# A change to a kernel

A Trainium2 kernel in Tile for eight cores. Each change is traced through the code before it is run; then its result is given, and at the end why.

## The inputs

From the reference program:

~~~python
kernel_name = 'mk_xattn_ffn_d2_seqx_r4_a006cb'
~~~

The reference program's inputs, by name, type and shape, before any split over the cores:

~~~text
x: bfloat16 [4, 512, 512]
ctx_1024: bfloat16 [4, 512, 256]
fside_BxSx2_0: bfloat16 [4, 512, 2]
L0_xattn_Wq: bfloat16 [128, 256]
L0_xattn_bq: bfloat16 [128]
L0_xattn_Wk: bfloat16 [128, 256]
L0_xattn_bk: bfloat16 [128]
L0_ffn_gate_w: bfloat16 [8, 512]
L0_ffn_gate_proj: bfloat16 [8, 352, 512]
L0_ffn_up_proj: bfloat16 [8, 352, 512]
L0_ffn_down_proj: bfloat16 [8, 512, 352]
L1_xattn_Wq: bfloat16 [512, 512]
L1_xattn_Wkv: bfloat16 [256, 1024]
L1_xattn_Wout: bfloat16 [512, 512]
L1_xattn_bout: bfloat16 [512]
L1_ffn_Wg: bfloat16 [1408, 512]
L1_ffn_Wu: bfloat16 [1408, 512]
L1_ffn_Wd: bfloat16 [512, 1408]
L1_ffn_Wr: bfloat16 [8, 512]
L1_ffn_Ag: bfloat16 [8, 16, 512]
L1_ffn_Bg: bfloat16 [8, 1408, 16]
L1_ffn_Au: bfloat16 [8, 16, 512]
L1_ffn_Bu: bfloat16 [8, 1408, 16]
L1_ffn_Ad: bfloat16 [8, 16, 1408]
L1_ffn_Bd: bfloat16 [8, 512, 16]
~~~

## The kernel

This version passes the check below. Parts that the changes do not touch are left out, as marked.

~~~python
import numpy as np
import concourse.bass as bass
from concourse import mybir
BF = mybir.dt.bfloat16
FH = mybir.dt.float16
F32 = mybir.dt.float32
U32 = mybir.dt.uint32
A = mybir.AluOpType
AF = mybir.ActivationFunctionType
X = mybir.AxisListType.X
EPS = 1e-5
CORES = [list(range(8))]
FO = (0, 128, 224)
def input_shard_spec():
    return {
        "x": (("core_a", "core_b"), "hbm", None),
        "ctx_1024": (("core_a", "core_b"), None, None),
        "fside_BxSx2_0": (("core_a", "core_b"), None, None),
    }
def _const_table():
    f = 10000.0 ** (-np.arange(4, dtype=np.float64) / 4)
    fk = np.tile(np.concatenate([f, f]), (128, 1))
    iota8 = np.tile(np.arange(8), (128, 1))
    rows = (np.arange(128) >= 32).astype(np.float32)[:, None]
    return np.concatenate([fk, iota8, rows, np.eye(128)], axis=1).astype(np.float32)
def _slot_table():
    slots = np.tile(np.arange(128) - 1000.0, (128, 1))
    before = np.triu(np.ones((128, 128)), 1)
    return np.concatenate([slots, before], axis=1).astype(np.float16)
def kernel(tc, ins, outs):
    nc = tc.nc
    V, S, G, T, D = nc.vector, nc.scalar, nc.gpsimd, nc.tensor, nc.sync
    from contextlib import ExitStack
    es = ExitStack()
    with es:
        cst = es.enter_context(tc.sbuf_pool(name="cst", bufs=1))
        wrk = es.enter_context(tc.sbuf_pool(name="wrk", bufs=2))
        ps = es.enter_context(tc.psum_pool(name="ps", bufs=1))
        es0 = ExitStack()
        w0w = es0.enter_context(tc.sbuf_pool(name="w0w", bufs=1))
        def ct(shape, dt, name):
            return cst.tile(shape, dt, name=name)
        PB = {"s": 3, "gu": 2, "acc": 1, "aacc": 1, "av": 1}
        def bank(tag, name, shape=None, dt=F32):
            return ps.tile(shape or [128, 512], dt, name=name, tag=tag, bufs=PB[tag])
        RB = {"pe": 6, "rp": 2, "l12": 2, "l3": 2, "l4": 2}
        def r1k(name, tag, dt=FH, shape=None):
            return wrk.tile(shape or [128, 512], dt, name=name, tag=tag, bufs=RB[tag])
        TB = {"lT12": 4, "lT3": 2, "lT4": 4}
        ET = mybir.EngineType
# ... lines 51 to 60 left out
        slots, before = tab2[:, 0:128], tab2[:, 128:256]
# ... lines 62 to 69 left out
        S.dma_start(out=bqk[:, 0:1], in_=ins["L0_xattn_bq"].rearrange("(p o) -> p o", o=1))
        S.dma_start(out=bqk[:, 1:2], in_=ins["L0_xattn_bk"].rearrange("(p o) -> p o", o=1))
        S.dma_start(out=xt[0][:], in_=ins["x"][0, 0:128, :])
        S.dma_start(out=xt[1][:], in_=ins["x"][0, 128:256, :])
        S.dma_start(out=tab[:], in_=tab_d[:, :])
        S.dma_start(out=tab2[:], in_=tab2_d[:, :])
        S.dma_start(out=pos[:, 0:4, :], in_=ins["fside_BxSx2_0"][0].rearrange("(j p) c -> p j c", p=128))
        S.activation(out=warm[:], in_=mhalf[:], func=AF.Exp)
        D.dma_start(out=ctxT[:], in_=ins["ctx_1024"][0], transpose=True)
        D.dma_start(out=wk0[:], in_=ins["L0_xattn_Wk"][:, :], transpose=True)
# ... lines 80 to 91 left out
        wkv = wrk.tile([128, 2, 1024], BF, name="wkv", tag="wkvo", bufs=1)
# ... lines 93 to 101 left out
        bnat = [
            cst.tile([128, 8, 176], BF, name="bgn"),
            cst.tile([128, 8, 176], BF, name="bun"),
            cst.tile([128, 8, 64], BF, name="bdn"),
        ]
        for c in range(4):
            r = slice(c * 704, (c + 1) * 704)
            q = slice(c * 1024, (c + 1) * 1024)
            gT.append(w0w.tile([128, 4, 704], BF, name=f"gT{c}"))
            uT.append(w0w.tile([128, 4, 704], BF, name=f"uT{c}"))
            d01.append(w0w.tile([128, 2, 1024], BF, name=f"d01_{c}"))
            d2.append(w0w.tile([128, 1, 1024], BF, name=f"d2_{c}"))
# ... lines 114 to 121 left out
        D.dma_start(out=bnat[0][:], in_=ins["L1_ffn_Bg"].rearrange("e (p a) r -> p e (a r)", a=11))
        D.dma_start(out=bnat[1][:], in_=ins["L1_ffn_Bu"].rearrange("e (p a) r -> p e (a r)", a=11))
        D.dma_start(out=bnat[2][:], in_=ins["L1_ffn_Bd"].rearrange("e (p a) r -> p e (a r)", a=4))
        identH = ct([128, 128], FH, "identH")
        identB = ct([128, 128], BF, "identB")
        ang = ct([128, 2, 6, 8], F32, "ang")
        kk1 = ct([128, 2, 6, 8], F32, "kk1")
        sc = ct([128, 2, 6, 8], F32, "sc")
        C16 = ct([128, 6, 8, 2], F32, "C16")
        nS8 = ct([128, 6, 8], F32, "nS8")
        S8 = sc[:, 1]
        def rope_angles():
            V.tensor_tensor(
                out=ang[:, 1].rearrange("p j (c h) -> p j c h", c=2),
                in0=pos[:].unsqueeze(3).to_broadcast([128, 6, 2, 4]),
                in1=fk[:].unsqueeze(1).to_broadcast([128, 6, 2, 4]),
                op=A.mult,
            )
            V.tensor_scalar_add(ang[:, 0], ang[:, 1], float(np.pi / 2))
            MAGIC = 12582912.0
            V.tensor_scalar(
                out=kk1[:], in0=ang[:], scalar1=float(1 / (2 * np.pi)), scalar2=MAGIC, op0=A.mult, op1=A.add
            )
            V.tensor_scalar(
                out=kk1[:], in0=kk1[:], scalar1=MAGIC, scalar2=float(-2 * np.pi), op0=A.subtract, op1=A.mult
            )
            V.tensor_tensor(out=kk1[:], in0=kk1[:], in1=ang[:], op=A.add)
        def rope_tables():
            S.activation(out=sc[:], in_=kk1[:], func=AF.Sin)
            G.tensor_copy(C16[:], sc[:, 0].unsqueeze(3).to_broadcast([128, 6, 8, 2]))
            G.tensor_scalar(out=nS8[:], in0=sc[:, 1], scalar1=-1.0, scalar2=None, op0=A.mult)
        def ln_sums(src, nm):
            st = wrk.tile([128, 6], F32, name="st_" + nm, tag="st_" + nm, bufs=1)
            V.bn_stats(out=st[:], in_=src)
            return st
        def ln_stats(src, nm, st=None):
            st = st or ln_sums(src, nm)
            mv = wrk.tile([128, 2], F32, name="mv_" + nm, tag="mv_" + nm, bufs=1)
            ve = wrk.tile([128, 1], F32, name="ve_" + nm, tag="ve_" + nm, bufs=1)
            rs = wrk.tile([128, 1], F32, name="rs_" + nm, tag="rs_" + nm, bufs=1)
            V.bn_aggr(out=mv[:], in_=st[:])
            V.tensor_scalar_add(ve[:], mv[:, 1:2], EPS)
            G.tensor_tensor(out=rs[:], in0=ve[:], in1=mhalf[:], op=A.pow)
            return mv, rs
        def ln_apply(src, dst, stats):
            mv, rs = stats
            V.tensor_scalar(out=dst, in0=src, scalar1=mv[:, 0:1], scalar2=rs[:], op0=A.subtract, op1=A.mult)
        def layernorm(src, dst, nm):
            ln_apply(src, dst, ln_stats(src, nm))
        def top2(lg, nm):
            t8 = wrk.tile([128, 8], F32, name="t8" + nm, tag="t8" + nm[0])
            ix = wrk.tile([128, 8], U32, name="ix" + nm, tag="ix" + nm[0])
            ixf = wrk.tile([128, 2], F32, name="ixf" + nm, tag="ixf" + nm[0])
            oh = wrk.tile([128, 2, 8], F32, name="oh" + nm, tag="oh" + nm[0])
            V.max(out=t8[:], in_=lg)
            V.max_index(out=ix[:], in_max=t8[:], in_values=lg)
            V.tensor_copy(ixf[:], ix[:, 0:2])
            for s in range(2):
                V.tensor_scalar(out=oh[:, s, :], in0=iota8, scalar1=ixf[:, s : s + 1], scalar2=None, op0=A.is_equal)
            return t8, oh
        def transposed(src, nm, tag, eng, ltag):
            p = bank(tag, "tp" + nm, [128, 4, 128], FH)
            for k in range(4):
                T.transpose(p[:, k, :], src[:, k * 128 : (k + 1) * 128], identH[:])
            dst = wrk.tile([128, 4, 128], FH, name="lT" + nm, tag=ltag, bufs=TB[ltag])
            if eng is S:
                S.copy(dst[:], p[:])
            else:
                V.tensor_copy(dst[:], p[:])
            return dst
        gates = {}
        def gate_act(pg, F, tanh, key):
            g = gates[key] = wrk.tile([128, 2, 128], FH, name="ga", tag="ga", bufs=6)
            S.activation(
                out=g[:, 0:F], in_=pg[:, 0, 0:F], func=AF.Tanh if tanh else AF.Silu, scale=0.5 if tanh else 1.0
            )
        def gate_mul(pg, F, tanh, key):
            g = gates.pop(key)
            if tanh:
                V.scalar_tensor_tensor(
                    out=g[:, 0:F], in0=g[:, 0:F], scalar=1.0, in1=pg[:, 0, 0:F], op0=A.add, op1=A.mult
                )
            return g
        xr = [ct([128, 512], F32, f"xr{t}") for t in range(2)]
        l2T = []
        TANH = {(1, 0): False, (1, 1): False}
        CAP = 128
        marks, keys, tws = [], [], []
        selT = ct([128, 2, 8, 128], FH, "selT")
        flag0 = ct([1, 1], U32, "flag0")
        def select(kh, t, e4):
            es_ = slice(4 * e4, 4 * e4 + 4)
            V.tensor_tensor(
                out=selb[:, 0, t, es_],
                in0=slots.unsqueeze(1).to_broadcast([128, 4, 128]),
                in1=kh[:, es_].unsqueeze(2).to_broadcast([128, 4, 128]),
                op=A.is_equal,
            )
        def route0(t):
            p = bank("gu", "rt", [128, 8])
            for k in range(4):
                T.matmul(p[:], lhsT=l2T[t][:, k, :], rhs=rwT[:, k, 0:8], start=k == 0, stop=k == 3)
            yield
            lg = wrk.tile([128, 8], F32, name="lg", tag="lg")
            V.tensor_copy(lg[:], p[:])
            t8, oh = top2(lg[:], f"r{t}")
            m = wrk.tile([128, 8], FH, name="m", tag="m")
            marks.append(m)
            V.tensor_tensor(out=m[:], in0=oh[:, 0, :], in1=oh[:, 1, :], op=A.add)
            yield
            p = bank("gu", "sl", [128, 8])
            T.matmul(p[:], lhsT=before, rhs=m[:], start=True, stop=t == 0)
            if t:
                T.matmul(p[:], lhsT=one[:].to_broadcast([128, 128]), rhs=marks[0][:], start=False, stop=True)
                pc = bank("gu", "cn", [1, 8])
                for i in range(2):
                    T.matmul(pc[:], lhsT=one[:], rhs=marks[i][:], start=i == 0, stop=i == 1)
            yield
            kf = wrk.tile([128, 8], F32, name="kf", tag="kf")
            kh = wrk.tile([128, 8], FH, name="kh", tag="kh")
            keys.append(kf)
            V.scalar_tensor_tensor(out=kh[:], in0=m[:], scalar=-1000.0, in1=p[:], op0=A.mult, op1=A.add)
            select(kh, t, 0)
            yield
            select(kh, t, 1)
            if t:
                cmax = wrk.tile([1, 1], F32, name="cmax", tag="cmax")
                V.tensor_reduce(out=cmax[:], in_=pc[:], axis=X, op=A.max)
                V.tensor_scalar(out=flag0[:], in0=cmax[:], scalar1=float(CAP), scalar2=None, op0=A.is_gt)
            yield
            V.tensor_copy(kf[:], kh[:])
            w2 = wrk.tile([128, 2], F32, name="w2", tag="w2")
            ee = wrk.tile([128, 1], F32, name="ee", tag="ee")
            V.tensor_tensor(out=ee[:], in0=t8[:, 0:1], in1=t8[:, 1:2], op=A.subtract)
            S.activation(out=ee[:], in_=ee[:], func=AF.Tanh, scale=0.5)
            yield
            for k, sg in ((0, 0.5), (1, -0.5)):
                V.tensor_scalar(out=w2[:, k : k + 1], in0=ee[:], scalar1=sg, scalar2=0.5, op0=A.mult, op1=A.add)
            tw = wrk.tile([128, 8], F32, name="tw", tag="tw")
            twh = wrk.tile([128, 8], FH, name="twh", tag="twh")
            tws.append(tw)
            V.tensor_scalar(out=tw[:], in0=oh[:, 0, :], scalar1=w2[:, 0:1], scalar2=None, op0=A.mult)
            V.scalar_tensor_tensor(out=tw[:], in0=oh[:, 1, :], scalar=w2[:, 1:2], in1=tw[:], op0=A.mult, op1=A.add)
            V.tensor_copy(twh[:], tw[:])
            G.tensor_tensor(
                out=selb[:, 1, t],
                in0=selb[:, 0, t],
                in1=twh[:].unsqueeze(2).to_broadcast([128, 8, 128]),
                op=A.mult,
            )
            yield
        def slots_T(t):
            p = bank("gu", "selp", [128, 8, 128], FH)
            for e in range(8):
                T.transpose(p[:, e, :], selb[:, 1, t, e, :], identH[:])
            (S.copy if t else V.tensor_copy)(selT[:, t], p[:])
        def dispatch(e4):
            for d in range(4):
                p = bank("gu" if e4 or d == 3 else "s", "xg")
                for t in range(2):
                    T.matmul(
                        p[:],
                        lhsT=l2[t][:, d * 128 : (d + 1) * 128],
                        rhs=selb[:, 0, t, 4 * e4 : 4 * e4 + 4, :].rearrange("p e s -> p (e s)"),
                        start=t == 0,
                        stop=t == 1,
                    )
                (S.copy if d % 2 else V.tensor_copy)(
                    xg[:, 4 * e4 : 4 * e4 + 4, d, :], p[:].rearrange("p (e s) -> p e s", e=4)
                )
                yield
        def overflow():
            f = nc.values_load(flag0[0:1, 0:1], engines=(ET.PE, ET.DVE, ET.Activation))
            with tc.If(f > 0):
                for e in range(8):
                    sl = r1k("osl", "pe", FH, [128, 2, 2, 128])
                    for t in range(2):
                        k2 = wrk.tile([128, 1], F32, name="k2", tag="k2")
                        V.tensor_scalar_add(k2[:], keys[t][:, e : e + 1], -float(CAP))
                        V.tensor_scalar(out=sl[:, 0, t], in0=slots, scalar1=k2[:], scalar2=None, op0=A.is_equal)
                        V.tensor_scalar(
                            out=sl[:, 1, t], in0=sl[:, 0, t], scalar1=tws[t][:, e : e + 1], scalar2=None, op0=A.mult
                        )
                    p = bank("gu", "ox", [128, 4, 128])
                    for d in range(4):
                        for t in range(2):
                            T.matmul(
                                p[:, d, :],
                                lhsT=l2[t][:, d * 128 : (d + 1) * 128],
                                rhs=sl[:, 0, t],
                                start=t == 0,
                                stop=t == 1,
                            )
                    xe = r1k("oxe", "pe", FH, [128, 4, 128])
                    V.tensor_copy(xe[:], p[:])
                    p = bank("gu", "oT", [128, 2, 128], FH)
                    for t in range(2):
                        T.transpose(p[:, t, :], sl[:, 1, t], identH[:])
                    slT = r1k("oslT", "pe", FH, [128, 2, 128])
                    V.tensor_copy(slT[:], p[:])
                    y = bank("acc", "oy")
                    for c in range(3):
                        f0 = (e % 2) * 352 + FO[c]
                        pg = bank("gu", "ogu", [128, 2, 128])
                        for gi, w in ((0, gT), (1, uT)):
                            for d in range(4):
                                T.matmul(
                                    pg[:, gi, :],
                                    lhsT=w[e // 2][:, d, f0 : f0 + 128],
                                    rhs=xe[:, d, :],
                                    start=d == 0,
                                    stop=d == 3,
                                )
                        g = r1k("og", "pe", BF, [128, 2, 128])
                        S.activation(out=g[:, 0], in_=pg[:, 0], func=AF.Silu)
                        V.scalar_tensor_tensor(
                            out=g[:, 1], in0=pg[:, 1], scalar=rowm if c == 2 else 1.0, in1=g[:, 0], op0=A.mult, op1=A.mult
                        )
                        T.matmul(y[:], lhsT=g[:, 1], rhs=down_w(e, c), start=c == 0, stop=c == 2)
                    ye = r1k("oye", "pe", BF)
                    V.tensor_copy(ye[:], y[:])
                    for t in range(2):
                        y = bank("gu", "oo")
                        T.matmul(y[:], lhsT=slT[:, t], rhs=ye[:], start=True, stop=True)
                        V.tensor_tensor(out=xr[t][:], in0=y[:], in1=xr[t][:], op=A.add)
        Kx = ct([128, 8, 512], FH, "Kx")
        Vx = ct([128, 4, 32, 17], BF, "Vx")
        Qz = []
        krx = [ct([128, 32, 32], FH, f"krx{j}") for j in range(2)]
        qrx = [ct([128, 32, 32], FH, f"qrx{t}") for t in range(2)]
        def rope_steps(p, j, dst):
            ra = r1k("ra", "rp")
            rb = r1k("rb", "rp")
            V.tensor_tensor(
                out=ra[:].rearrange("p (h d) -> p h d", h=32),
                in0=p[:].rearrange("p (h d) -> p h d", h=32),
                in1=C16[:, j].rearrange("p a b -> p (a b)").unsqueeze(1).to_broadcast([128, 32, 16]),
                op=A.mult,
            )
            yield
            pv = p[:].rearrange("p (h d two) -> p h d two", h=32, two=2)
            rv = rb[:].rearrange("p (h d two) -> p h d two", h=32, two=2)
            for o, s in ((0, nS8[:, j]), (1, S8[:, j])):
                V.tensor_tensor(
                    out=rv[:, :, :, o], in0=pv[:, :, :, 1 - o], in1=s.unsqueeze(1).to_broadcast([128, 32, 8]), op=A.mult
                )
            yield
            V.tensor_tensor(
                out=dst[:, :, 0:16],
                in0=ra[:].rearrange("p (h d) -> p h d", h=32),
                in1=rb[:].rearrange("p (h d) -> p h d", h=32),
                op=A.add,
            )
            yield
        LIMIT = 200.0
        kn = ct([128, 4, 32], BF, "kn")
        knm = ct([128, 1], BF, "knm")
        kmax = ct([1, 1], F32, "kmax")
        def norms(src, dst, square=True):
            if square:
                sq = r1k("sq", "rp", BF, [128, 32, 16])
                G.tensor_tensor(out=sq[:], in0=src[:, :, 0:16], in1=src[:, :, 0:16], op=A.mult)
            else:
                sq = src
            for w in (8, 4, 2):
                G.tensor_tensor(out=sq[:, :, 0:w], in0=sq[:, :, 0:w], in1=sq[:, :, w : 2 * w], op=A.add)
            G.tensor_tensor(out=dst, in0=sq[:, :, 0], in1=sq[:, :, 1], op=A.add)
        def top_norm(col, out, tag):
            p = bank(tag, "tn", [1, 128])
            T.matmul(p[:], lhsT=col, rhs=identB[:], start=True, stop=True)
            V.tensor_reduce(out=out, in_=p[:], axis=X, op=A.max)
        unsafe = {}
        def check(t, qs, tag):
            qn = wrk.tile([128, 1], BF, name="qn", tag="qn")
            qmax = wrk.tile([1, 1], F32, name="qmax", tag="qmax")
            V.tensor_reduce(out=qn[:], in_=qs[:], axis=X, op=A.max)
            yield
            top_norm(qn[:], qmax[:], tag)
            flag = unsafe[t] = wrk.tile([1, 1], U32, name="flag", tag="flag")
            V.tensor_scalar(
                out=flag[:], in0=qmax[:], scalar1=kmax[:], scalar2=LIMIT * LIMIT, op0=A.mult, op1=A.is_ge
            )
# ... lines 404 to 420 left out
        def shift_queries(t, tag):
            f = nc.values_load(unsafe[t][0:1, 0:1], engines=(ET.PE, ET.DVE))
            with tc.If(f > 0):
                for g in range(8):
                    for i in range(4):
# ... lines 426 to 428 left out
                        mx = wrk.tile([128, 1], F32, name="mx", tag="mx", bufs=4)
                        V.tensor_reduce(out=mx[:], in_=p[:], axis=X, op=A.max)
                        V.tensor_scalar(
                            out=qrx[t][:, 4 * g + i, 16:17], in0=mx[:], scalar1=-1.0 / 256, scalar2=None, op0=A.mult
                        )
                for _ in place_queries(t, tag):
                    pass
        def clear_keys():
            G.memset(Vx[:, :, :, 16:17], 1.0)
            for j in range(2):
                G.memset(krx[j][:, :, 17:32], 0.0)
                G.memset(krx[j][:, :, 16:17], 256.0)
        def clear_queries(t):
            Qz.append(wrk.tile([128, 8, 4, 128], FH, name=f"Qz{t}", tag=f"qz{t}", bufs=1))
            for g in range(8):
                tc.keep_in_program_order(G.memset(Qz[t][:, g], 0.0))
        def vals(j, tag="av"):
            p = bank(tag, "vv")
            for c in range(2):
                T.matmul(
                    p[:],
                    lhsT=ctxT[:, c, j * 128 : (j + 1) * 128],
                    rhs=wkv[:, c, 512:1024],
                    start=c == 0,
                    stop=c == 1,
                )
            S.copy(Vx[:, j, :, 0:16], p[:].rearrange("p (h d) -> p h d", h=32))
        kps = {}
        def keys_mm(j):
            p = kps[j] = bank("av" if j else "aacc", "kk")
            for c in range(2):
                T.matmul(
                    p[:],
                    lhsT=ctxT[:, c, j * 128 : (j + 1) * 128],
                    rhs=wkv[:, c, 0:512],
                    start=c == 0,
                    stop=c == 1,
                )
        def keys_t(j):
            p = bank("av" if j else "aacc", "kxp", [128, 8, 128], FH)
            for g in range(8):
                T.transpose(
                    p[:, g, :], krx[j % 2][:, 4 * g : 4 * g + 4, :].rearrange("p h u -> p (h u)"), identH[:]
                )
            S.copy(Kx[:, :, j * 128 : (j + 1) * 128], p[:])
# ... lines 474 to 477 left out
        NA = (11, 11, 4)
        def sort(n_):
            if True:
                src, na = bnat[n_], NA[n_]
                srts[n_] = wrk.tile([128, 11, 128], BF, name="srt", tag="srt", bufs=2)
                tc.keep_in_program_order(
                    G.tensor_copy(
                        srts[n_][:, 0:na, :].rearrange("p a (e r) -> p a e r", e=8),
                        src[:].rearrange("p e (a r) -> p a e r", a=na),
                    )
                )
        def lora_b():
            for n_, dst in enumerate((bgT, buT, bdT)):
# ... lines 491 to 501 left out
                if n_ == 0:
                    sort(2)
        GROUPS0, last_mm = [], [None]
        for e in range(0, 8, 2):
            GROUPS0 += [[(e, 0), (e, 1)], [(e + 1, 0), (e + 1, 1)], [(e, 2), (e + 1, 2)]]
        def down_w(e, c):
            q, o = e // 2, (e % 2) * 512
            return d01[q][:, c, o : o + 512] if c < 2 else d2[q][:, 0, o : o + 512]
        ct0 = []
        def ffn0():
            N = len(GROUPS0)
            pgs, hws, ys, yes, outb = {}, {}, {}, {}, []
            for k in range(N + 4):
                if k < N:
                    pg = pgs[k] = bank("s", "gu0", [128, 2, 2, 128])
                    for gi, w in ((0, gT), (1, uT)):
                        for fi, (e, c) in enumerate(GROUPS0[k]):
                            f0 = (e % 2) * 352 + FO[c]
                            for d in range(4):
                                T.matmul(
                                    pg[:, gi, fi, :],
                                    lhsT=w[e // 2][:, d, f0 : f0 + 128],
                                    rhs=xg[:, e, d, :],
                                    start=d == 0,
                                    stop=d == 3,
                                )
                        if gi == 1:
                            gate_act(pg, 2, False, ("f0", k))
                        yield
                if 1 <= k <= N:
                    i = k - 1
                    sg = gate_mul(pgs[i], 2, False, ("f0", i))
                    hws[i] = wrk.tile([128, 2, 128], BF, name="hw", tag="hw", bufs=4)
                    V.scalar_tensor_tensor(
                        out=hws[i][:],
                        in0=pgs[i][:, 1],
                        scalar=rowm if GROUPS0[i][0][1] == 2 else 1.0,
                        in1=sg[:],
                        op0=A.mult,
                        op1=A.mult,
                    )
                if 3 <= k < N + 3:
                    i = k - 3
                    for fi, (e, c) in enumerate(GROUPS0[i]):
                        if c == 0:
                            ys[e] = bank("gu", "yo")
                        T.matmul(ys[e][:], lhsT=hws[i][:, fi, :], rhs=down_w(e, c), start=c == 0, stop=c == 2)
                        if c == 2:
                            yes[e] = wrk.tile([128, 512], BF, name="ye", tag="ye", bufs=3)
                            (S.copy if e % 2 else V.tensor_copy)(yes[e][:], ys[e][:])
                if k >= 4 and GROUPS0[k - 4][0][1] == 2:
                    if not outb:
                        outb += [bank("acc", "out0"), bank("aacc", "out1")]
                    for t in range(2):
                        for e, _ in GROUPS0[k - 4]:
# ... lines 557 to 559 left out
                yield
            V.tensor_tensor(out=xr[0][:], in0=outb[0][:], in1=xr[0][:], op=A.add)
            ct0.append(ln_stats(xr[0][:], "c0"))
            V.tensor_tensor(out=xr[1][:], in0=outb[1][:], in1=xr[1][:], op=A.add)
        ans = {}
        def att_prep(t, prep):
# ... lines 566 to 570 left out
            else:
                st = ct0[0]
                keep_warm(4, "acc")
                yield
                yield
# ... lines 576 to 579 left out
            yield
            G.tensor_tensor(out=xr[t][:], in0=xr[t][:], in1=boutb[:], op=A.add)
            p = bank(prep, f"tpc{t}", [128, 4, 128], FH)
            for k in range(4):
                T.transpose(p[:, k, :], l3[:, k * 128 : (k + 1) * 128], identH[:])
            if t == 0:
                top_norm(knm[:], kmax[:], "av")
                keep_warm(2, "acc")
            l3T = wrk.tile([128, 4, 128], FH, name=f"lTc{t}", tag="lT3", bufs=2)
            V.tensor_copy(l3T[:], p[:])
# ... lines 590 to 595 left out
            if t == 0:
                keep_warm(6, "acc")
            yield
            yield
            rope = rope_steps(p, 4 + t, qrx[t])
            next(rope)
            yield
            next(rope)
            qs = wrk.tile([128, 32], BF, name="qs", tag="qs")
            if t == 0:
                sq = r1k("sq", "pe", BF, [128, 32, 16])
                S.activation(out=sq[:], in_=p[:].rearrange("p (h d) -> p h d", h=32), func=AF.Square)
                norms(sq, qs[:], square=False)
            yield
# ... lines 610 to 621 left out
        def att_units():
            pes, avs = {}, {}
            def values(n):
# ... lines 625 to 642 left out
                if u % 16 == 15:
                    gh = u // 16
                    rd = wrk.tile([128, 16], F32, name="rd", tag="rd")
# ... lines 646 to 652 left out
            for n in range(64):
# ... lines 654 to 663 left out
                pes[n] = r1k("pe", "pe", BF)
                S.activation(out=pes[n][:], in_=p[:], func=AF.Exp, scale=0.25)
                if n >= 2:
                    values(n - 2)
# ... lines 668 to 671 left out
        def att_end(t, tag):
# ... lines 673 to 678 left out
            anT = wrk.tile([128, 4, 128], FH, name=f"lTn{t}", tag="lT3", bufs=2)
# ... lines 680 to 685 left out
            yield
            V.tensor_tensor(out=xr[t][:], in0=p[:], in1=xr[t][:], op=A.add)
            yield
        GROUPS1 = [(0, 1), (2, 3), (4, 5), (6, 7), (8, 9), (10,)]
        l4Ts, mTs, xas = {}, {}, {}
        def ffn1_prep(t, prep):
# ... lines 692 to 701 left out
            l4T = l4Ts[t] = wrk.tile([128, 4, 128], FH, name=f"lTd{t}", tag="lT4", bufs=4)
            (S.copy if t else V.tensor_copy)(l4T[:], p[:])
            yield
        def ffn1_route(t, prep):
# ... lines 706 to 710 left out
            lg = wrk.tile([128, 8], F32, name="lg1", tag="lg1")
            V.tensor_copy(lg[:], p[:])
            nm = wrk.tile([128, 1], F32, name="nm", tag="nm")
            ex = wrk.tile([128, 8], F32, name="ex", tag="ex")
            sx = wrk.tile([128, 1], F32, name="sx", tag="sx")
            pr = wrk.tile([128, 2], F32, name="pr", tag="pr")
            mk = wrk.tile([128, 4, 8], FH, name="mk", tag="mk")
            t8, oh = top2(lg[:], f"s{t}")
            V.tensor_scalar_mul(nm[:], t8[:, 0:1], -1.0 if TANH[1, t] else -0.5)
            V.tensor_copy(mk[:, 0, :], oh[:, 0, :])
            V.tensor_tensor(out=mk[:, 1, :], in0=oh[:, 1, :], in1=oh[:, 0, :], op=A.subtract)
            yield
            yield
# ... lines 724 to 732 left out
            mT = mTs[t] = wrk.tile([128, 4, 128], FH, name="mT", tag="lT4", bufs=4)
            V.tensor_copy(mT[:, 0:2], p[:, 0:2])
            xa = xas[t] = wrk.tile([128, 2, 2, 128], FH, name="xa", tag="xa")
            px = bank(prep, "xap", [128, 2, 128]) if prep != "aacc" else bank("acc", "xap", [128, 2, 128])
            for gi, w in ((0, agT), (1, auT)):
                for d in range(4):
# ... lines 739 to 750 left out
            if TANH[1, t]:
                S.activation(out=ex[:], in_=t8[:], func=AF.Exp, bias=nm[:], scale=1.0, accum_out=sx[:])
                yield
                yield
            else:
                S.activation(out=ex[:], in_=t8[:], func=AF.Tanh, bias=nm[:], scale=0.5)
                yield
                yield
                e2 = wrk.tile([128, 8], F32, name="e2", tag="e2")
                V.tensor_scalar(out=e2[:], in0=ex[:], scalar1=-1.0, scalar2=1.0, op0=A.mult, op1=A.add)
                V.reciprocal(out=e2[:], in_=e2[:])
                V.scalar_tensor_tensor(out=ex[:], in0=ex[:], scalar=1.0, in1=e2[:], op0=A.add, op1=A.mult)
                V.tensor_reduce(out=sx[:], in_=ex[:], axis=X, op=A.add)
            V.reciprocal(out=sx[:], in_=sx[:])
            V.tensor_scalar(out=pr[:], in0=ex[:, 0:2], scalar1=sx[:], scalar2=2.0, op0=A.mult, op1=A.mult)
            for s in range(2):
                V.tensor_scalar(
                    out=mk[:, 2 + s, :], in0=oh[:, s, :], scalar1=pr[:, s : s + 1], scalar2=None, op0=A.mult
                )
            V.tensor_copy(mx16[:, 2:4], mk[:, 2:4].unsqueeze(3).to_broadcast([128, 2, 8, 16]))
# ... lines 771 to 780 left out
        def ffn1(t, tags, ob, acct, aacct, lag, ntanh):
            l4T = l4Ts[t]
            N = len(GROUPS1)
            gus, hbs, hss = {}, {}, {}
            accs = []
            def open_acc():
                accs.append(bank(acct, f"acc1_{t}"))
                accs.append(bank(aacct, f"aacc{t}", [128, 2, 128]))
            def base(g):
                fs = GROUPS1[g]
# ... lines 791 to 804 left out
                hbs[g] = wrk.tile([128, 2, 128], BF, name="hb", tag="hb", bufs=6)
                hss[g] = wrk.tile([128, 2, 2, 128], BF, name="hs", tag="hs", bufs=6)
# ... lines 807 to 820 left out
            def mul(g, k):
                F = len(GROUPS1[g])
# ... lines 823 to 873 left out
            else:
                for g in range(N + 5):
# ... lines 876 to 891 left out
                    yield
            acc, aacc = accs
            dm = wrk.tile([128, 2, 128], BF, name="dm", tag="dm")
            V.tensor_tensor(out=dm[:], in0=aacc[:], in1=mTs[t][:, 2:4, :], op=A.mult)
            yield
            for s in range(2):
                T.matmul(acc[:], lhsT=dm[:, s, :], rhs=bdT[:], start=False, stop=s == 1, skip_group_check=True)
            yield
            w = 512 // len(ob)
            for i, o in enumerate(ob):
                cs = slice(i * w, i * w + w)
                V.scalar_tensor_tensor(
                    out=o[:], in0=acc[:, cs], scalar=0.5 if ntanh else 1.0, in1=xr[t][:, cs], op0=A.mult, op1=A.add
                )
        wz = ct([128, 128], BF, "wz")
        def keep_warm(n, tag):
            p = bank(tag, "wz")
            for _ in range(n):
                T.matmul(
                    p[:].rearrange("p (a b) -> p a b", a=4),
                    lhsT=wz[:],
                    rhs=wz[:].unsqueeze(1).to_broadcast([128, 4, 128]),
                    start=True,
                    stop=True,
                )
        def warmer(ns, tag):
            for n in ns:
                if n:
                    keep_warm(n, tag)
                yield
        def run(*gens, until=None, steps=10**6, unit=10**6):
            live = [[g, n, 0] for g, n in gens]
            for _ in range(steps):
                if not live or done[0] >= unit:
                    return
                k = min(live, key=lambda v: (v[2] + 1) / v[1])
                try:
                    next(k[0])
                    k[2] += 1
                except StopIteration:
                    live.remove(k)
                    if k[0] is until:
                        return
        def chain(*gs):
            for g in gs:
                yield from g
        WgT = WuT = agT = auT = WdT = adT = every = wout = None
        def late_out():
            nonlocal wout
            wout = wrk.tile([128, 4, 512], BF, name="wout", tag="wkvo", bufs=1)
            D.dma_start(out=wout[:], in_=ins["L1_xattn_Wout"].rearrange("(k p) n -> p k n", p=128))
        def late_weights():
# ... lines 944 to 946 left out
            WgT = late.tile([128, 4, 1408], BF, name="WgT")
            WuT = late.tile([128, 4, 1408], BF, name="WuT")
            agT = late.tile([128, 4, 128], BF, name="agT")
            auT = late.tile([128, 4, 128], BF, name="auT")
            WdT = late.tile([128, 11, 512], BF, name="WdT")
            adT = late.tile([128, 11, 128], BF, name="adT")
            every = [
                [late.tile([128, 8, 512 // n], BF, name=f"every{t}{i}") for i in range(n)] for t, n in enumerate((1, 2))
# ... lines 955 to 961 left out
        def gather(t):
            n = len(ob[t])
            with tc.collective(replica_groups=CORES, shared_outs=[e[:] for e in every[t]], sems=n) as cc:
                for e, o, sem in zip(every[t], ob[t], cc.sems):
                    cc.remote_dma_broadcast_einops(e[:], o[:], remote_sem=sem, repeat="R p f -> S p R f")
                for e, sem in zip(every[t], cc.sems):
                    cc.wait_inc(sem, 16, acquire=[e[:]])
            with tc.If(nc.sync.partition_id() == 0):
                rows = outs[0].rearrange("b (h t p) (n d) -> t n p (b h) d", h=2, t=2, n=n)
                for i, e in enumerate(every[t]):
                    D.dma_start(out=rows[t, i], in_=e[:])
# ... lines 973 to 979 left out
        with tc.manual_schedule(engines={ET.PE, ET.Activation, ET.DVE}):
# ... lines 981 to 986 left out
            for w, b, dst in ((wk0, 1, kT), (wq0, 0, qT)):
                p = bank("gu", "qk")
                for c in range(2):
                    T.matmul(p[:], lhsT=w[:, c, :], rhs=ctxT[:, c, :], start=c == 0, stop=c == 1)
                if b == 0:
                    for cs in (slice(0, 128), slice(128, 512)):
                        V.tensor_scalar(out=dst[:, cs], in0=p[:, cs], scalar1=bqkf[:, 0:1], scalar2=None, op0=A.add)
                else:
                    S.activation(out=dst[:], in_=p[:], func=AF.Identity, bias=bqkf[:, 1:2], scale=1.0)
            V.tensor_copy(identH[:], identF)
            ln_apply(xt[0][:], l1[0][:], sa[0])
            V.tensor_copy(identB[:], identF)
            P0, dg, sums, mxs = [], [], [], []
            def energy(i, tag="s"):
                p = bank(tag, "en")
                T.matmul(p[:], lhsT=qT[:, i * 128 : (i + 1) * 128], rhs=kT[:], start=True, stop=True)
                mx = wrk.tile([128, 1], F32, name="mx", tag="mx", bufs=4)
                V.tensor_reduce(out=mx[:], in_=p[:], axis=X, op=A.max, negate=True)
                P0.append(r1k(f"P0_{i}", "pe"))
                sums.append(wrk.tile([128, 1], F32, name="ss", tag="ss", bufs=4))
                S.activation(out=P0[i][:], in_=p[:], func=AF.Exp, bias=mx[:], scale=1.0, accum_out=sums[i][:])
            def diag(i):
                V.reciprocal(out=sums[i][:], in_=sums[i][:])
                dg.append(ct([128, 128], FH, f"dg{i}"))
                V.tensor_scalar(out=dg[i][:], in0=identH[:], scalar1=sums[i][:], scalar2=None, op0=A.mult)
            keep_warm(3, "aacc")
            energy(0)
            energy(1)
            energy(2)
            energy(3, "av")
            l1T.append(transposed(l1[0], "a0", "gu", S, "lT12"))
            keys_mm(0)
            diag(0)
            st1 = ln_sums(xt[1][:], "a1")
            vals(0, "acc")
            diag(1)
            pr_ = bank("gu", "rwp", [128, 4, 16], BF)
            for k in range(4):
                T.transpose(pr_[:, k, :], rw[:, k * 128 : (k + 1) * 128], identB[0:16, 0:16])
            diag(2)
            diag(3)
            sa.append(ln_stats(xt[1][:], "a1", st1))
            V.tensor_copy(rwT[:], pr_[:])
            for j in range(4):
                if j == 1:
                    ln_apply(xt[1][:], l1[1][:], sa[1])
                p = bank("s", "at")
                for i in range(4):
                    T.matmul(
                        p[:, i * 128 : (i + 1) * 128],
                        lhsT=P0[i][:, j * 128 : (j + 1) * 128],
                        rhs=dg[i][:],
                        start=True,
                        stop=True,
                    )
                if j == 0:
                    S.copy(attT[:, j, :], p[:])
                elif j == 2:
                    S.copy(attT[:, j, :], p[:])
                else:
                    V.tensor_copy(attT[:, j, :], p[:])
            l1T.append(transposed(l1[1], "a1", "gu", S, "lT12"))
            xm = []
            for t in range(2):
                xm.append(bank("acc" if t == 0 else "gu", "xm"))
                for j in range(4):
                    T.matmul(xm[t][:], lhsT=l1T[t][:, j, :], rhs=attT[:, j, :], start=j == 0, stop=j == 3)
            S.activation(out=warm[:], in_=mhalf[:], func=AF.Silu)
            vals(1, "s")
            vals(2, "s")
            l2 = [r1k(f"l2_{t}", "l12") for t in range(2)]
            V.tensor_tensor(out=xr[0][:], in0=xm[0][:], in1=xt[0][:], op=A.add)
            sb0 = ln_stats(xr[0][:], "b0")
            V.tensor_tensor(out=xr[1][:], in0=xm[1][:], in1=xt[1][:], op=A.add)
            ln_apply(xr[0][:], l2[0][:], sb0)
            l2T.append(transposed(l2[0], "b0", "gu", S, "lT12"))
            selb = wrk.tile([128, 2, 2, 8, 128], FH, name="selb", tag="qz0", bufs=1)
            xg = wrk.tile([128, 8, 4, 128], FH, name="xg", tag="qz1", bufs=1)
            r0, r1 = route0(0), route0(1)
            next(r0)
            sb1 = ln_stats(xr[1][:], "b1")
            vals(3, "s")
            keys_mm(1)
            keep_warm(2, "s")
            next(r0)
            ln_apply(xr[1][:], l2[1][:], sb1)
            next(r0)
            l2T.append(transposed(l2[1], "b1", "gu", S, "lT12"))
            next(r1)
            keep_warm(5, "s")
            next(r0)
            next(r1)
            next(r1)
            next(r1)
            g0 = dispatch(0)
            next(g0)
            next(g0)
            next(r0)
            next(g0)
            next(r1)
            for _ in g0:
                pass
            f0, g1 = ffn0(), dispatch(1)
            next(f0)
            next(f0)
            for i in range(4):
                next(g1)
                next(f0)
            rope_angles()
            rope_tables()
            for _ in range(2):
                for r in (r0, r1):
                    next(r, None)
            next(f0)
            next(f0)
            overflow()
            for t in range(2):
                G.memset(qrx[t][:, :, 16:32], 0.0)
            next(f0)
            next(f0)
            slots_T(0)
            next(f0)
            next(f0)
            slots_T(1)
            clear_queries(0)
            def rest():
                for j in range(4):
                    yield from rope_steps(kps[j], j, krx[j % 2])
                    norms(krx[j % 2], kn[:, j])
                    yield
                    yield
                    keys_t(j)
                    yield
                    yield
                    if 1 <= j < 3:
                        keys_mm(j + 1)
                        yield
            rk = rest()
            run((f0, 36), (rk, 34), until=rk)
            late_out()
            sort(0)
            sort(1)
            for _ in f0:
                pass
            clear_queries(1)
            late_weights()
            S.activation(out=warm[:], in_=mhalf[:], func=AF.Exp)
            p0, lb = att_prep(0, "s"), lora_b()
            run((p0, 25), (lb, 16), until=p0)
            shift_queries(0, "s")
            ua = att_units()
            p1 = att_prep(1, "gu")
            run((ua, 20), (p1, 26), (lb, 20), until=p1)
            run((ua, 2), (lb, 2), unit=22)
            shift_queries(1, "gu")
            run((ua, 2), (lb, 2), unit=34)
            for _ in lb:
                pass
            e0 = chain(att_end(0, "gu"), ffn1_prep(0, "aacc"))
            run((ua, 14), (e0, 15), until=e0)
            r0 = ffn1_route(0, "aacc")
            f10 = ffn1(0, ["gu", "gu", "s", "s", "s"], ob[0], "acc", "aacc", 2, 2)
            run((ua, 16), (r0, 16), (f10, 6), until=ua)
            for _ in r0:
                pass
            e1 = chain(att_end(1, "av"), ffn1_prep(1, "av"))
            run((e1, 17), (f10, 12), (warmer((0, 1, 1), "acc"), 17), until=e1)
            f11 = ffn1(1, ["gu", "s", "s", "s", "gu", "gu"], ob[1], "acc", "aacc", 2, 0)
            r1 = ffn1_route(1, "av")
            run((r1, 20), (f10, 14), steps=12)
            run((r1, 12), (f10, 9), (f11, 7), until=f10)
            gather(0)
            run((r1, 10), (f11, 9), until=r1)
            for _ in f11:
                pass
        gather(1)
~~~

## The check

Each version is built for the chip and then run in the instruction-level simulator with its race detector on. The run must end, and the outputs must be finite and agree with the reference within bounds. A version can fail by a data race, a semaphore race, a deadlock, NaN or inf, wrong values, a read of memory that it has not written, or a refusal by the build. The simulator fills memory that was never written with NaN and refuses most reads of bytes that still belong to an earlier tile. Tile gives a tile its slot at its first write; tiles of one tag take their slots in the order in which the code first writes them, while other ready work may be reordered; a deadlock over slots is found when the kernel is built.

## Change 1, to the kernel above

~~~diff
--- before.py
+++ after.py
@@ -206,7 +206,7 @@
         l2T = []
         TANH = {(1, 0): False, (1, 1): False}
         CAP = 128
-        marks, keys, tws = [], [], []
+        marks, keys, picks = [], [], []
         selT = ct([128, 2, 8, 128], FH, "selT")
         flag0 = ct([1, 1], U32, "flag0")
         def select(kh, t, e4):
@@ -225,6 +225,7 @@
             lg = wrk.tile([128, 8], F32, name="lg", tag="lg")
             V.tensor_copy(lg[:], p[:])
             t8, oh = top2(lg[:], f"r{t}")
+            picks.append((t8, oh))
             m = wrk.tile([128, 8], FH, name="m", tag="m")
             marks.append(m)
             V.tensor_tensor(out=m[:], in0=oh[:, 0, :], in1=oh[:, 1, :], op=A.add)
@@ -237,9 +238,8 @@
                 for i in range(2):
                     T.matmul(pc[:], lhsT=one[:], rhs=marks[i][:], start=i == 0, stop=i == 1)
             yield
-            kf = wrk.tile([128, 8], F32, name="kf", tag="kf")
             kh = wrk.tile([128, 8], FH, name="kh", tag="kh")
-            keys.append(kf)
+            keys.append(kh)
             V.scalar_tensor_tensor(out=kh[:], in0=m[:], scalar=-1000.0, in1=p[:], op0=A.mult, op1=A.add)
             select(kh, t, 0)
             yield
@@ -249,19 +249,9 @@
                 V.tensor_reduce(out=cmax[:], in_=pc[:], axis=X, op=A.max)
                 V.tensor_scalar(out=flag0[:], in0=cmax[:], scalar1=float(CAP), scalar2=None, op0=A.is_gt)
             yield
-            V.tensor_copy(kf[:], kh[:])
-            w2 = wrk.tile([128, 2], F32, name="w2", tag="w2")
-            ee = wrk.tile([128, 1], F32, name="ee", tag="ee")
-            V.tensor_tensor(out=ee[:], in0=t8[:, 0:1], in1=t8[:, 1:2], op=A.subtract)
-            S.activation(out=ee[:], in_=ee[:], func=AF.Tanh, scale=0.5)
-            yield
-            for k, sg in ((0, 0.5), (1, -0.5)):
-                V.tensor_scalar(out=w2[:, k : k + 1], in0=ee[:], scalar1=sg, scalar2=0.5, op0=A.mult, op1=A.add)
-            tw = wrk.tile([128, 8], F32, name="tw", tag="tw")
+            tw = weights(t)
+            yield
             twh = wrk.tile([128, 8], FH, name="twh", tag="twh")
-            tws.append(tw)
-            V.tensor_scalar(out=tw[:], in0=oh[:, 0, :], scalar1=w2[:, 0:1], scalar2=None, op0=A.mult)
-            V.scalar_tensor_tensor(out=tw[:], in0=oh[:, 1, :], scalar=w2[:, 1:2], in1=tw[:], op0=A.mult, op1=A.add)
             V.tensor_copy(twh[:], tw[:])
             G.tensor_tensor(
                 out=selb[:, 1, t],
@@ -270,8 +260,20 @@
                 op=A.mult,
             )
             yield
+        def weights(t):
+            t8, oh = picks[t]
+            w2 = wrk.tile([128, 2], F32, name="w2", tag="w2")
+            ee = wrk.tile([128, 1], F32, name="ee", tag="ee")
+            V.tensor_tensor(out=ee[:], in0=t8[:, 0:1], in1=t8[:, 1:2], op=A.subtract)
+            S.activation(out=ee[:], in_=ee[:], func=AF.Tanh, scale=0.5)
+            for k, sg in ((0, 0.5), (1, -0.5)):
+                V.tensor_scalar(out=w2[:, k : k + 1], in0=ee[:], scalar1=sg, scalar2=0.5, op0=A.mult, op1=A.add)
+            tw = wrk.tile([128, 8], F32, name="tw", tag="tw")
+            V.tensor_scalar(out=tw[:], in0=oh[:, 0, :], scalar1=w2[:, 0:1], scalar2=None, op0=A.mult)
+            V.scalar_tensor_tensor(out=tw[:], in0=oh[:, 1, :], scalar=w2[:, 1:2], in1=tw[:], op0=A.mult, op1=A.add)
+            return tw
         def slots_T(t):
-            p = bank("gu", "selp", [128, 8, 128], FH)
+            p = bank("acc", "selp", [128, 8, 128], FH)
             for e in range(8):
                 T.transpose(p[:, e, :], selb[:, 1, t, e, :], identH[:])
             (S.copy if t else V.tensor_copy)(selT[:, t], p[:])
@@ -293,6 +295,7 @@
         def overflow():
             f = nc.values_load(flag0[0:1, 0:1], engines=(ET.PE, ET.DVE, ET.Activation))
             with tc.If(f > 0):
+                tws = [weights(t) for t in range(2)]
                 for e in range(8):
                     sl = r1k("osl", "pe", FH, [128, 2, 2, 128])
                     for t in range(2):
@@ -1092,23 +1095,15 @@
             for i in range(4):
                 next(g1)
                 next(f0)
+            overflow()
+            next(f0)
+            next(f0)
+            for r in (r0, r1, r0, r1):
+                next(r, None)
             rope_angles()
             rope_tables()
-            for _ in range(2):
-                for r in (r0, r1):
-                    next(r, None)
-            next(f0)
-            next(f0)
-            overflow()
             for t in range(2):
                 G.memset(qrx[t][:, :, 16:32], 0.0)
-            next(f0)
-            next(f0)
-            slots_T(0)
-            next(f0)
-            next(f0)
-            slots_T(1)
-            clear_queries(0)
             def rest():
                 for j in range(4):
                     yield from rope_steps(kps[j], j, krx[j % 2])
@@ -1122,7 +1117,12 @@
                         keys_mm(j + 1)
                         yield
             rk = rest()
-            run((f0, 36), (rk, 34), until=rk)
+            run((f0, 5), (rk, 4), steps=9)
+            slots_T(0)
+            run((f0, 2), (rk, 2), steps=4)
+            slots_T(1)
+            clear_queries(0)
+            run((f0, 28), (rk, 28), until=rk)
             late_out()
             sort(0)
             sort(1)
~~~

### Trace

1. Hunks in order.
   - `tws` at kernel scope becomes `picks`.
   - `route0` appends `(t8, oh)` to `picks`.
   - Tile `kf` (tag `kf`) goes, and `keys` now holds the fp16 `kh`.
   - The `w2`/`ee`/`tw` arithmetic moves into `weights(t)`. The yield that stood between the Tanh and its use goes, and one follows `weights`.
   - `slots_T` takes PSUM tag `acc` (one bank) instead of `gu` (two).
   - `overflow` calls `weights(t)` twice inside the `If`, using tags `w2`, `ee`, `tw`.
   - The driver calls `overflow()` after 6 steps of `f0`, then 2 steps of `f0`, four route steps, and the rope tables. `slots_T` and `clear_queries(0)` now sit between short runs of `f0` and `rk`.

2. Is `flag0` written before the moved `overflow()` reads it? New `route0` yields are: Y1 logits, Y2 mask, Y3 slot matmul, Y4 `kh` and `select 0`, Y5 `select 1` and flag, Y6 `weights`, Y7 `twh`. `next(r0)` occurs three times, then once after `keep_warm(5, "s")`, then once between the `g0` steps, which makes 5. `next(r1)` occurs 1 + 3 + 1 = 5 times. Both therefore stand at Y5. `V.tensor_scalar(out=flag0[:], ...)` ran in r1's fifth step, ahead of `overflow()`. `keys` and `picks` each have two entries. Closed.

3. Do the names resolve? `weights` is defined after the body of `route0`, but that body runs only at `next`, long after the definition. `tws` is now local to `overflow`, and both of its uses are there. `done` in `run` is on an unprinted line; the first `run` call is still after `rk = rest()`, so its binding is no earlier than before.

4. Is `kh` a legal and equal replacement for `kf`? `kf` was a copy of `kh`, so the values are identical. The read is `V.tensor_scalar_add(k2[:], keys[t][:, e : e + 1], -float(CAP))`, a stream input of fp16 with an fp32 output. The scalar operand of the following `is_equal` is `k2`, still F32. Values are about -1000 plus a count up to 255, and integers of that size are exact in fp16. Tag `kh` has `wrk`'s 2 buffers and two tiles, so neither is displaced before `overflow`.

5. Lifetimes in `picks`. `top2` uses tags `t8r` and `ohr`, 2 buffers each, with two route tiles. The later `top2` calls use `s`, giving tags `t8s` and `ohs`. So `t8` and `oh` survive to the final `weights(1)`.

6. `weights` inside the `If`: are engines and slots right? It uses V and S only, and `values_load` names PE, DVE and Activation. `tws` holds two `tw` tiles on 2 slots, both read until e=7. `w2` and `ee` have two tiles each. After the branch, r0's Y6 makes a third `tw`, whose slot is freed by the last `tws[0]` read, traced earlier. r1's Y6 makes the fourth. Then `twh` for t=0 reads the third and for t=1 the fourth: two live on two slots. Closed.

7. Does removing the yield break the Tanh handoff? V writes `ee`, S rewrites it, V reads it. These are tracked tile accesses, so semaphores follow. S's preceding work is traced earlier and needs nothing later from V. It costs only a stall.

8. PSUM at `overflow()`. `f0` yields three times per k below N=12. After 6 steps k=0 and k=1 are complete; `pgs[1]` holds one `s` bank. `ys[0] = bank("gu", ...)` first comes at the end of k=3, step 12. `dispatch(1)` evacuated its `gu` banks in the same steps, and `pc` was read at r1's fifth step. So both `gu` banks and `acc` (last `xm[0]`, already read) can be obtained by `overflow`.

9. Result of adding early: `overflow` adds into `xr[t]`, and `ffn0` adds `outb` to the same tile at its end. `sb0` and `sb1`, which read `xr`, are traced earlier. Both adds are on DVE with tracked dependencies, so the sum is kept.

10. Does `slots_T` on `acc` collide with `out0`? `outb` is opened when `GROUPS0[k-4][0][1] == 2`, first k=6, at the end of that trip, step 21. Before the short runs `f0` has 8 steps. `run((f0, 5), (rk, 4), steps=9)` selects f, rk, f, rk, f, rk, f, then a tie at 1.0 goes to f, then rk: 5 and 4. So f0 = 13 and rk = 4 at `slots_T(0)`. The next run gives 2 and 2: f0 = 15 and rk = 6 at `slots_T(1)`. Both precede 21. `selp` for t=1 waits for V's copy of the first, traced before it; `out0` waits for the S copy. The size is 8·128·2 = 2048 bytes, one bank. Closed.

11. Is `selT` ready for its reader? The lines 557 to 559 that form the output are left out, but their trip starts at step 21, after both copies. The source `selb[:, 1, t]` is written by G in each route's Y7. `for r in (r0, r1, r0, r1)` takes both from Y5 to Y7 before `slots_T`.

12. Could `aacc` deadlock? `kps[0]` sits in the single `aacc` bank and `out1` wants it at f0 step 21. `rk` reads `kps[0]` in steps 1 and 2; `keys_t(0)` takes `aacc` in step 6, which falls before `slots_T(1)`, and is evacuated by `S.copy` there. Thus `out1` comes after it. Later keys use `av` alone, in an order internal to `rk`.

13. `clear_queries(0)` writes `Qz0` in `selb`'s slot (`qz0`, one buffer). The last `selb` read is in `slots_T(1)`, traced immediately before, so the memset has a release to wait on. Could G blocked there stall V? `rp` has 2 slots: `ra0`, `rb0`, `sq0` on `ra0`'s slot, then `ra1` at rk step 8 and `rb1` needing `sq0` released by G. G's possible wait is on PE's `slots_T(1)`, traced at rk 6, which needs only V work older than `ra1`. No cycle.

14. Rope tables: `rope_angles` and `rope_tables` now follow the routes but precede `rk`'s first step, so `C16` and `nS8` have writers before `rope_steps`. The `qrx` memset precedes `att_prep`.

15. Final run. `f0` has 12·3 + 4 = 40 yields, 25 left. `rk` has 30 yields, so 25 calls left including the one that stops. With equal rates each gets 25 calls; `f0`'s closing adds and `ct0.append` run in `for _ in f0`, before `att_prep(0)` reads `ct0[0]`. `clear_queries(1)` on `xg`'s slot still follows that loop. `late_out` waits for `wkv`, whose last reader is `keys_mm(3)` in `rk`, already traced.

16. Weighing: no step leaves a fault. The riskiest new access is the one-bank `acc` used by `slots_T` beside `out0`, with `keys_t(0)` against `out1`. The counts 13 and 15 against 21, and rk 6, close both. Residual doubt lies in the tiles made inside the `If`. The forecast is that the version passes.

Verdict before the run: it passes the check (chance of passing: 90 in 100).

### Result

The version passed the check.

## Why change 1 passed

A near version deadlocked:

~~~text
concourse.bass_interp.DeadlockException: Deadlock detected!
Tile wout_1615 (needed by I-1616, InstDMACopy from kernel.py::945) is waiting for a slot of tag 'wkvo' of pool 'wrk' (bufs=1); all of that tag's slots are held by wkv_140.
Tile kxp_1371 (needed by I-1372, InstMatmult from kernel.py::473) is waiting for a slot of tag 'aacc' of pool 'ps' (bufs=1); all of that tag's slots are held by out1_1366.
If the tiles on a line above must be live at the same time, raise bufs= for their tag or give some of them another tag.
Core 0, ins I-1373, InstMatmult from kernel.py::473 deadlocked waiting for instruction I-1372, InstMatmult from kernel.py::473 to start in instruction I-1373
[cut]
~~~

From that version to this one:

~~~diff
--- before.py
+++ after.py
@@ -1105,11 +1105,4 @@
             for t in range(2):
                 G.memset(qrx[t][:, :, 16:32], 0.0)
-            for _ in range(5):
-                next(f0)
-            slots_T(0)
-            next(f0)
-            next(f0)
-            slots_T(1)
-            clear_queries(0)
             def rest():
                 for j in range(4):
@@ -1125,5 +1118,10 @@
                         yield
             rk = rest()
-            run((f0, 36), (rk, 34), until=rk)
+            run((f0, 5), (rk, 4), steps=9)
+            slots_T(0)
+            run((f0, 2), (rk, 2), steps=4)
+            slots_T(1)
+            clear_queries(0)
+            run((f0, 28), (rk, 28), until=rk)
             late_out()
             sort(0)
~~~

The delicate spot is the single `aacc` bank. `kps[0]` holds it first, `keys_t(0)` takes it in `rk` step 6, and `ffn0` takes it for `out1` in `f0` step 21, the tail of k=6. `out1` keeps it until the closing `V.tensor_tensor` on `xr[1]`, behind later PE matmuls. The tag's tiles get slots in code order, so in these interleaved runs `keys_t(0)` must come first.

Here `run((f0, 5), (rk, 4), steps=9)` brings `f0` from 8 to 13 and `rk` to 4; `run((f0, 2), (rk, 2), steps=4)` brings them to 15 and 6. `kxp` is thus traced, with its `S.copy`, six `f0` steps before `out1`.

The near version reached `f0` step 15 with `rk` at 0. Its `run((f0, 36), (rk, 34), until=rk)` takes `f0` first: the sixth such step is 21, chosen at 6/36 against 6/34, so `out1` is opened before `rk` step 6. The message shows it: `kxp_1371` waits for `aacc`, held by `out1_1366`. The `kxp` transposes stand on PE ahead of the matmuls that finish `out1`. The `wout_1615` line follows from this: `wkv` is still needed by `keys_mm(3)`, later on PE.

The rule, a slot at the first write and first writes in code order, comes from the check's text. Tile found that cycle, so nothing reached a chip.

The trace in hindsight. Step 12 decided it, with the counts of step 10: `keys_t(0)` at `rk` 6 and `out1` at `f0` 21. Both recount correctly, as do the 40 yields of `f0`, the 30 of `rk` and the 25 calls of step 15. Step 4 is false in "Values are about -1000 plus a count up to 255": this holds only where `m` is 1; elsewhere the key is the bare count, 0 to 255. Both ranges are exact in fp16, so the closure stands. Step 11 is false in "their trip starts at step 21": the trip k=6 starts at step 19, and only its tail, with the left-out lines, runs in step 21, as step 10 says. The two `selT` copies, traced at 13 and 15, still come before it. Step 11 also leaned on left-out lines for the reader of `selT`, and step 3 on the unprinted binding of `done`. The pass settles the doubt over tiles made inside the `If` only as far as building goes; whether that arm ran is not shown.

To carry over. To carry over, as a check: when generators that share a one-buffer PSUM tag are re-paced, count the step at which each first writes its tile, and check that the short-lived tile comes before the accumulator that holds the bank to the end, or after the accumulator's last read.
